# A change to a kernel

A Trainium2 kernel in raw Bass. Each change is traced through the code before it is run; then its result is given, and at the end why.

## The inputs

From the reference program:

~~~python
kernel_name = 'mk_xattn_ffn_d2_seqx_r8_77e9d5'
~~~

The reference program's inputs, by name, type and shape:

~~~text
x: float32 [4, 256, 256]
itok_BxS_13_99985: int32 [4, 256]
ctx_2048: float32 [4, 256, 256]
L0_ffn_weight: bfloat16 [256, 256]
L1_xattn_Wq: float32 [256, 256]
L1_xattn_bq: float32 [256]
L1_xattn_Wkv: float32 [256, 512]
L1_xattn_bkv: float32 [512]
L1_xattn_Wp: float32 [256, 256]
L1_xattn_bp: float32 [256]
L1_ffn_weight: float32 [256, 256]
L1_ffn_bias: float32 [256]
~~~

## The kernel

This version passes the check below. Parts that the changes do not touch are left out, as marked.

~~~python
from contextlib import ExitStack
import concourse.bass as bass
from concourse import mybir
P = 128
F32 = mybir.dt.float32
BF16 = mybir.dt.bfloat16
I16 = mybir.dt.int16
I32 = mybir.dt.int32
F16 = mybir.dt.float16
ALU = mybir.AluOpType
ACT = mybir.ActivationFunctionType
AX = mybir.AxisListType
EPS = 1e-5
ROUND = 1.5 * 2.0 ** 23
E4M3_MAX = 448.0
E4M3_MIN_NORMAL = 2.0 ** -6
# ... lines 17 to 26 stand in the diff
HALF_UNIT = 2.0 ** 24
DIVIDE_AT = 8
def build(nc, x, tok, ctx_in, w8, wq, bq, wkv, bkv, wp, bp, wt, bt, scratch, out):
    T = x.shape[0] * x.shape[1]
    D = x.shape[2]
    NT = T // P
    NK = ctx_in.shape[0] * ctx_in.shape[1]
    KT = NK // P
    E = ctx_in.shape[0]
    C = D // P
    H = 16
    HD = D // H
    NP = H // 2
# ... lines 40 to 48 stand in the diff
        def sb(name, shape, dt=F32):
            return st.enter_context(nc.sbuf_tensor(name, shape, dt))
        def sem(name):
            return st.enter_context(nc.semaphore(name))
        xs = sb("xs", [P, NT, D])
        hs = sb("hs", [P, NT, D])
        tokens = sb("tokens", [P, NT], I32)
        tri = sb("tri", [P, P])
        colsum = sb("colsum", [E * NT, P])
# ... lines 58 to 63 stand in the diff
        expert = sb("expert", [P, 2, NT])
        is_main = sb("is_main", [P, NT])
        not_main = sb("not_main", [P, NT])
        extra = sb("extra", [P, E - 1, NT])
        clamped = sb("clamped", [P, E - 1])
        tile_expert = sb("tile_expert", [P, NT], I32)
# ... lines 70 to 72 left out
        token_of = sb("token_of", [P, NT], I32)
# ... lines 74 to 76 left out
        ctxT = sb("ctxT", [P, C, NK])
        wkv_s = sb("wkv_s", [P, C, 2 * D])
# ... lines 79 to 82 left out
        bkv_b = sb("bkv_b", [P, 2 * D])
# ... lines 84 to 86 left out
        identf = sb("identf", [P, P])
# ... lines 88 to 92 left out
        kv = sb("kv", [P, KT, 2 * D])
        kmax = sb("kmax", [P, KT, H])
        kscale = sb("kscale", [P, KT, H])
        kinv = sb("kinv", [P, KT, H])
        kq = sb("kq", [P, KT, H, HD])
        krest = sb("krest", [P, KT, H, HD])
        ksplit = sb("ksplit", [P, KT * H, 4, HD], BF16)
        keysT = sb("keysT", [P, NP, NK], BF16)
        vmax = sb("vmax", [P, D])
        vmaxT = sb("vmaxT", [P, C])
        vscT = sb("vscT", [P, C])
        vinvT = sb("vinvT", [P, C])
        vdiag = sb("vdiag", [P, C, P])
# ... lines 106 to 121 left out
        stats = sb("stats", [P, NT, 6])
        mv = sb("mv", [P, NT, 2])
        vareps = sb("vareps", [P, NT])
# ... lines 125 to 132 stand in the diff
        hmax1 = sb("hmax1", [P, 1])
        h1 = sb("h1", [1, 2])
# ... lines 135 to 138 left out
        NG = NT // G
        fe = sb("fe", [P, 2, G * D])
# ... lines 141 to 148 stand in the diff
        qinv = sb("qinv", [P, NT, H])
        qint = ksplit[:, :, :, :].rearrange("p (t h) s d -> p t h (s d)", h=H)
        qT = kv[:, :, :].bitcast(BF16).rearrange("p t (j q) -> p t j q", q=P)
# ... lines 152 to 156 left out
        probT = ksplit[:, :, :, :].rearrange("p a s d -> p (a s d)").bitcast(I16).rearrange(
# ... lines 158 to 160 left out
        att = krest[:, :, :, :].rearrange("p t h d -> p t (h d)")
        attT = sb("attT", [P, 2, 2 * C, P])
# ... lines 163 to 191 stand in the diff
        keys_turned = [sem(f"keys_turned{r}") for r in range(KT)]
        vmax_ready, vdiag_ready, vn_ready, vals_ready = sem("vmax_ready"), sem("vdiag_ready"), sem("vn_ready"), sem("vals_ready")
        scaled_wp = sem("scaled_wp")
        hmax_ready, hinv_ready, hdiv_ready = sem("hmax_ready"), sem("hinv_ready"), sem("hdiv_ready")
        h8_ready, h8T_full, h8T_ready = sem("h8_ready"), sem("h8T_full"), sem("h8T_ready")
        o8_full, o8_ready, x2_ready = sem("o8_full"), sem("o8_ready"), sem("x2_ready")
        h3T_full, h3T_ready, q_full, qraw_ready = sem("h3T_full"), sem("h3T_ready"), sem("q_full"), sem("qraw_ready")
        qinv_ready, qint_ready, qcopy_ready = sem("qinv_ready"), sem("qint_ready"), sem("qcopy_ready")
        qT_full, qT_by_act, qT_by_dve = sem("qT_full"), sem("qT_by_act"), sem("qT_by_dve")
        s_full, max_ready, scaled_max, bias_ready = sem("s_full"), sem("max_ready"), sem("scaled_max"), sem("bias_ready")
        exp_done, pv_done = sem("exp_done"), sem("pv_done")
        turned = [sem(f"turned{i}") for i in range(PAIRS)]
        qcur_ready, linv_ready, att_ready, x3b_ready = sem("qcur_ready"), sem("linv_ready"), sem("att_ready"), sem("x3b_ready")
        attT_full, attT_ready, proj_full = sem("attT_full"), sem("attT_ready"), sem("proj_full")
        h4T_full, h4T_ready, tern_full, x4_ready = sem("h4T_full"), sem("h4T_ready"), sem("tern_full"), sem("x4_ready")
        def pair_turned(eng, t, w):
            eng.wait_ge(turned[w % PAIRS], t * (16 * (NP // PAIRS)) + 16 * (w // PAIRS + 1))
        def prob_of(w):
            return (prob_low if w % PAIRS < 2 else prob_high)[:, w % 2, :]
        def before(t, u, d=1):
# ... lines 212 to 223 left out
                body(t, t % NS)
        job_list = [("main", t) for t in range(FIRST_MAINS)] + [("extra", e) for e in range(1, E)]
# ... lines 226 to 232 stand in the diff
        PRODUCT_BANKS = [0, 1, 6, 7]
        block = st.enter_context(nc.Block())
        @block.sync
        def _(sp):
            for g in range(2):
                sp.dma_start(ctx[:, 4 * g:4 * g + 4, :], ctx_v[:, 4 * g:4 * g + 4, :]).then_inc(ld_ctx[g], 16)
            sp.dma_start(wkv_s[:, :, :], wkv.rearrange("(c p) n -> p c n", p=P)).then_inc(ld_wkv, 16)
            sp.dma_start(w8_s[:, :, :], w8.rearrange("(c p) n -> p c n", p=P)).then_inc(ld_w8, 16)
            sp.dma_start(wt_s[:, :, :], wt.rearrange("(c p) n -> p c n", p=P)).then_inc(ld_wt, 16)
            sp.dma_start(wq_s[:, :, :], wq.rearrange("(c p) n -> p c n", p=P)).then_inc(ld_wq, 16)
# ... lines 243 to 252 stand in the diff
                sp.dma_start_transpose(keysT[:, :, r * P:(r + 1) * P],
                                       ksplit[:, r * H:(r + 1) * H, :, :].rearrange("p a s d -> p (a s d)")).then_inc(
                                           keys_turned[r], 16)
            def attention(t, k):
                for w in range(NP):
                    sp.wait_ge(exp_done, count(t, 2 * w + 1))
                    if not (first_tile(t) and w < PAIRS):
                        sp.wait_ge(pv_done, count(*before(t, 2 * w + 1, 2 * PAIRS)))
                    sp.dma_start_transpose(probT[:, w % PAIRS, :, :], prob_of(w)).then_inc(turned[w % PAIRS], 16)
            sp.wait_ge(qT_full, NT)
            tiles(sp, attention)
        @block.gpsimd
        def _(pool):
            n = [0]
            def step(ins):
                n[0] += 1
                ins.then_inc(pool_done, 1)
                pool.wait_ge(pool_done, n[0])
            g = nc.gpsimd
            g.memset(identf[:, :], 0.0).then_inc(consts, 1)
# ... lines 273 to 277 left out
            for m in (identf, identb):
                g.affine_select(out=m[:, :], in_=m[:, :], compare_op=ALU.not_equal, fill=1.0, base=0,
# ... lines 280 to 295 stand in the diff
                if signal is None:
# ... lines 297 to 305 stand in the diff
                g.tensor_copy(extra_h[:, e, :], hs[:, b, :]).then_inc(extra_ready, 1)
                g.tensor_copy(extra_mask[:, e:e + 1], extra[:, e, b].unsqueeze(1)).then_inc(extra_ready, 1)
            g.memset(ksplit[:, :, PARTS, :], 0.0).then_inc(consts, 1)
            k3 = krest[:, :, :, :].rearrange("p r h d -> p (r h) d")
            pool.wait_ge(kround, 2)
            g.tensor_tensor(krest[:, :, :, :], kq[:, :, :, :],
                            kscale[:, :, :].unsqueeze(3).broadcast_to([P, KT, H, HD]), ALU.mult).then_inc(kd_ready, 1)
            pool.wait_ge(khi, 2)
# ... lines 314 to 324 stand in the diff
            for k in range(2):
                pool.wait_ge(sums3_ready, k + 1)
                inverse_root(k * NT // 2, (k + 1) * NT // 2, rstd3)
            def exp_bias(t, u):
# ... lines 329 to 332 left out
                g.tensor_scalar(ebias[:, slot], nmax[:, slot], qcur[:, u:u + 1], LN255,
                                ALU.mult, ALU.add).then_inc(bias_ready, 1)
            def attention(t, k):
# ... lines 336 to 339 left out
                for u in range(H):
                    exp_bias(t, u)
                    if u == H // 2:
                        g.tensor_tensor(xs[:, t, :], xs[:, t, :], bp_b[:, :], ALU.add).then_inc(x3b_ready, 1)
# ... lines 344 to 346 left out
            def fourth_root(g2):
                pool.wait_ge(sums4_ready, g2 + 1)
                inverse_root(G * g2, G * g2 + G, rstd4)
            def scatter_output(g2):
                pool.wait_ge(x4_ready, g2 + 1)
                for t in range(G * g2, G * g2 + G):
# ... lines 353 to 359 stand in the diff
            fourth_root(3)
# ... lines 361 to 363 left out
        @block.scalar
# ... lines 365 to 387 stand in the diff
                             scale=rstd[:, t:t + 1]).then_inc(h2_ready, 1)
            def key_parts(s):
                k3 = krest[:, :, :, :].rearrange("p r h d -> p (r h) d")
                for i, (need, done) in enumerate(((kd_ready, khi), (krest1, kmid))):
                    if s - KEY_PARTS[i] in (0, 1):
                        rows = slice((s - KEY_PARTS[i]) * KT * H // 2, (s - KEY_PARTS[i] + 1) * KT * H // 2)
                        act.wait_ge(need, 1)
# ... lines 395 to 409 stand in the diff
            a.activation(warm[:, 1:2], half[:, 0:1], ACT.Exp).then_inc(act_done, 1)
            act.wait_ge(hinv_ready, 1)
            for g in range(NG):
                hg = hs[:, G * g:G * g + G, :].rearrange("p t d -> p (t d)")
                a.activation(hg, hg, ACT.Copy, scale=hinv[:, 0:1]).then_inc(hdiv_ready, 1)
# ... lines 415 to 420 left out
            def scale_o8(g):
# ... lines 422 to 424 left out
                a.activation(o8[:, g % 2, :], ps[:, g % 2, :], ACT.Copy, scale=sab[:, 0:1]).then_inc(o8_ready, 1)
# ... lines 426 to 430 left out
            def copy_group(g, full, dst, bank, free_after, signal):
                act.wait_ge(full, g + 1)
# ... lines 433 to 447 left out
            def head_exp(t, k, u):
# ... lines 449 to 452 left out
                a.activation(prob_of(w)[:, (u % 2) * NK:(u % 2 + 1) * NK], score_banks(k, u), ACT.Exp,
                             bias=ebias[:, u % 4:u % 4 + 1], scale=qscale[:, t, u:u + 1],
# ... lines 455 to 472 left out
        def _(dve):
            v = nc.vector
            n = [0]
            def step(ins):
                n[0] += 1
                ins.then_inc(dve_done, 1)
                dve.wait_ge(dve_done, n[0])
            dve.wait_ge(ld_tok, 16)
# ... lines 481 to 484 left out
            for e in range(1, E - 1):
                v.tensor_tensor(mask[:, e, :], ge[:, e - 1, :], ge[:, e, :], ALU.subtract)
            v.tensor_copy(mask[:, E - 1, :], ge[:, E - 2, :]).then_inc(mask_ready, 1)
            dve.wait_ge(colsum_full, 1)
            v.tensor_copy(colsum[:, :], ps[0:E * NT, 4, 0:P]).then_inc(colsum_ready, 1)
            dve.wait_ge(ranks_full, 1)
# ... lines 491 to 503 stand in the diff
            step(v.tensor_tensor(not_main[:, :], expert[:, 0, :], expert[:, 1, :], ALU.not_equal))
            step(v.tensor_copy(start_tile[:, :], clamped[:, :]))
            for e in range(1, E):
                v.scalar_tensor_tensor(extra[:, e - 1, :], expert[:, 0, :], float(e), not_main[:, :],
# ... lines 508 to 516 stand in the diff
                dve.wait_ge(wide_full, wide_uses[0])
            def wide_free(ins):
                ins.then_inc(wide_used, 1)
                dve.wait_ge(wide_used, wide_uses[0])
            def fp8_round(t, e, q, signal):
                step(v.tensor_scalar(e.bitcast(I32), t.bitcast(I32), 0x7F800000, None, ALU.bitwise_and))
                step(v.tensor_scalar(e, e, E4M3_MIN_NORMAL, E4M3_ROUND, ALU.max, ALU.mult))
                step(v.tensor_tensor(t, t, e, ALU.add))
                v.tensor_tensor(q, t, e, ALU.subtract).then_inc(signal, 1)
            def weights(r):
                if r == 0:
                    dve.wait_ge(ld_w8, 16)
                    v.tensor_reduce(wamax[:, :], w8_s[:, :, :], AX.XY, ALU.max,
                                    apply_absolute_value=True).then_inc(w_ready, 1)
                if r == 1:
                    wide_wait()
                    wide_free(v.tensor_reduce(w1[:, 0:1], ps[0:1, 5, 0:P], AX.X, ALU.max))
                    v.tensor_scalar(w1[:, 1:2], w1[:, 0:1], 1.0 / E4M3_MAX, 1e-12, ALU.mult, ALU.max).then_inc(w_ready, 1)
                if r == 3:
                    wide_wait()
                    wide_free(v.tensor_copy(w8scale[:, :], ps[:, 5, 0:1]))
                    step(v.reciprocal(w8inv[:, :], w8scale[:, :]))
                    step(v.tensor_scalar(w8t[:, :], w8_s[:, :, :].rearrange("p c n -> p (c n)"), w8inv[:, 0:1], None, ALU.mult))
                    fp8_round(w8t[:, :], w8e[:, :], w8q[:, :, :].rearrange("p c n -> p (c n)"), w_ready)
# ... lines 541 to 582 stand in the diff
                    wide_wait()
                    wide_free(v.tensor_reduce(vmaxT[:, :], ps[:, 7, 0:D].rearrange("p (c q) -> p c q", c=C),
                                              AX.X, ALU.max))
                    step(v.tensor_scalar(vscT[:, :], vmaxT[:, :], 1.0 / 127.0, 1e-8, ALU.mult, ALU.max))
                    step(v.reciprocal(vinvT[:, :], vscT[:, :]))
# ... lines 588 to 594 stand in the diff
                    step(v.tensor_scalar(thr[:, :], thr[:, :], 1.0 / D, 0.7, ALU.mult, ALU.mult))
                    for c in range(C):
                        last = v.tensor_scalar(wlow[:, c, :], wt_s[:, c, :], nthr[:, c:c + 1], None, ALU.is_lt)
                    step(last)
                    for c in range(C):
# ... lines 600 to 614 stand in the diff
                dve.wait_ge(h2_ready, t + 1)
# ... lines 616 to 627 stand in the diff
                kind, which = job_list[j]
                if kind == "extra":
                    dve.wait_ge(extra_ready, 2 * which)
                    row, rows_mask = xs[:, first_tiles[which - 1], :], extra_mask[:, which - 1:which]
                else:
                    row, rows_mask = xs[:, which, :], is_main[:, which:which + 1]
                v.scalar_tensor_tensor(row, y, rows_mask, row, ALU.mult, ALU.add).then_inc(y_added, 1)
                dve.wait_ge(y_added, j + 1)
            def second_sums(t):
                step(v.bn_stats(stats[:, t, :], xs[:, t, :]))
                v.bn_aggr(mv[:, t, :], stats[:, t, :]).then_inc(sums2_ready, 1)
            dve.wait_ge(sched_ready, 1)
            first_tiles = [dve.value_load(start_tile[0:1, e:e + 1], min_val=0, max_val=NT - 1) for e in range(E - 1)]
            for s in range(JOBS + 2):
# ... lines 642 to 648 left out
                    largest_h(t)
# ... lines 650 to 655 stand in the diff
            wide_free(v.tensor_reduce(h1[:, 0:1], ps[0:1, 7, 0:P], AX.X, ALU.max))
            v.tensor_scalar(h1[:, 1:2], h1[:, 0:1], 1.0 / E4M3_MAX, 1e-12, ALU.mult, ALU.max).then_inc(hmax_ready, 1)
            wide_wait()
            wide_free(v.tensor_copy(hscale[:, :], ps[:, 7, 0:1]))
            v.tensor_tensor(sab[:, :], hscale[:, :], w8scale[:, :], ALU.mult)
            v.reciprocal(hinv[:, :], hscale[:, :]).then_inc(hinv_ready, 1)
# ... lines 662 to 721 left out
            for k in range(2):
# ... lines 723 to 729 left out
                part = slice(k * h2, (k + 1) * h2)
# ... lines 731 to 795 left out
        def _(pe):
# ... lines 797 to 800 left out
            pairs = E * NT
            m.matmul(ps[0:pairs, 4, 0:P], masks, onesf[:, :], start=True, stop=True).then_inc(colsum_full, 1)
            m.matmul(ps[:, 5, 0:pairs], tri[:, :], masks, start=True, stop=False)
            pe.wait_ge(colsum_ready, 1)
# ... lines 805 to 817 stand in the diff
                    pe.wait_ge(w_ready, 1)
                    pe.wait_ge(sched_ready, 1)
                    m.transpose(wide[0:1, 0:P], wamax[:, 0:1], identf[:, :]).then_inc(wide_full, 1)
                if r == 2:
                    pe.wait_ge(w_ready, 2)
                    pe.wait_ge(wide_used, 1)
# ... lines 824 to 878 stand in the diff
                        for i in range(C):
# ... lines 880 to 914 stand in the diff
            pe.wait_ge(hmax_ready, NT + 2)
            pe.wait_ge(wide_used, 7)
            m.matmul(ps[:, 7, 0:1], onesf[0:1, :], h1[:, 1:2], start=True, stop=True).then_inc(wide_full, 1)
            pe.wait_ge(wide_used, 8)
# ... lines 919 to 961 left out
            def scores(t, k, u):
                if not (first_tile(t) and u < NS):
                    pe.wait_ge(exp_done, count(*before(t, u, NS)))
                bank = 2 * score_buffer(k, u)
# ... lines 966 to 1046 left out
def kernel(**inputs):
# ... lines 1048 to 1058 left out
    scratch = nc.dram_tensor("scratch", (shape[0] * shape[1], shape[2] + 1), mybir.dt.float32, kind="Internal").ap()
# ... lines 1060 to 1062 left out
~~~

## The check

Each version is built for the chip and then run in the instruction-level simulator with its race detector on. The run must end, and the outputs must be finite and agree with the reference within bounds. A version can fail by a data race, a semaphore race, a deadlock, NaN or inf, wrong values, a read of memory that it has not written, or a refusal by the build. The simulator fills memory that was never written with NaN and refuses most reads of bytes that still belong to an earlier tile.

## Change 1, to the kernel above

~~~diff
--- before.py
+++ after.py
@@ -17,10 +17,12 @@
 E4M3_ROUND = 1.5 * 2.0 ** 20
 LN255 = 5.541263545158426
 VOCAB = 12500
-FIRST_MAINS = 3
+FIRST_MAINS = 5
+EARLY_NORMS = 3
+ROOT_GROUPS = ((0, 1), (1, 3), (3, 5), (5, 7), (7, 8))
 QT_BY_DVE = (5, 7)
-KEY_PARTS = (4, 6)
-NORM_AT = 4
+KEY_PARTS = (8, 11)
+KV_FIRST = 5
 PARTS = 3
 PAIRS = 4
 WEIGH_LAG = 6
@@ -40,9 +42,8 @@
     PER = VOCAB // E
     SCALE = 1.0 / HD ** 0.5
     assert (T, D, NK, E) == (1024, 256, 1024, 4)
-    x_v = x.rearrange("b s d -> (b s) d").rearrange("(p t) d -> p t d", t=NT)
+    x_rows = x.rearrange("b s d -> (b s) d")
     out_rows = out.rearrange("b s d -> (b s) d")
-    sorted_v = scratch.rearrange("(t p) d -> p t d", p=P)
     tok_v = tok.rearrange("b s -> (b s)").rearrange("(p t) -> p t", t=NT)
     ctx_v = ctx_in.rearrange("e r d -> (e r) d").rearrange("(r p) d -> p r d", p=P)
     with ExitStack() as st:
@@ -58,6 +59,15 @@
         ranks = sb("ranks", [P, E, NT])
         dest_f = sb("dest_f", [P, NT])
         dest = sb("dest", [P, NT], I32)
+        dest_lane = sb("dest_lane", [P, NT], I32)
+        dest_tile = sb("dest_tile", [P, NT], I32)
+        token_f = sb("token_f", [P, NT])
+        lane = sb("lane", [P, P], I32)
+        id_parts_i = sb("id_parts_i", [P, NT, 2, NT], I32)
+        id_parts = sb("id_parts", [P, NT, 2, NT])
+        at_lane = sb("at_lane", [P, NT, P], BF16)
+        at_tile = sb("at_tile", [P, NT, NT])
+        ids = sb("ids", [P, NT, 2, NT], BF16)
         starts = sb("starts", [P, E])
         rowid_i = sb("rowid_i", [P, 2, NT], I32)
         rowid = sb("rowid", [P, 2, NT])
@@ -125,8 +135,8 @@
         rstd = sb("rstd", [P, NT])
         nmr = sb("nmr", [P, NT])
         hT = sb("hT", [P, 2, 2 * C, P])
-        zz = sb("zz", [P, 2, D])
         sig = sb("sig", [P, 2, D])
+        square = sb("square", [P, 2, D])
         gu = sb("gu", [P, 2, D])
         guT = sb("guT", [P, 2, C, P])
         hmax = sb("hmax", [P, NT])
@@ -141,8 +151,6 @@
         h8 = sb("h8", [P, 2, G * D], BF16)
         h8T = sb("h8T", [P, 2, G * C, P], BF16)
         o8 = sb("o8", [P, 2, G * D], BF16)
-        record = ksplit[:, :, :, :].rearrange("p a s d -> p (a s d)").bitcast(F32)[:, 0:NT * (D + 1)].rearrange(
-            "p (t d) -> p t d", d=D + 1)
         qraw = kq
         qmax = sb("qmax", [P, NT, H])
         qscale = sb("qscale", [P, NT, H])
@@ -163,29 +171,30 @@
         x4 = vq
         ps = st.enter_context(nc.psum_tensor("ps", [P, 8, 512], F32))
         TRB = [4, 5]
-        KVB = [6, 7, 2, 3]
+        KVB = [6, 7]
         NS = 3
         PV_BANKS = [6, 7, 6]
         ld_ctx = [sem("ld_ctx0"), sem("ld_ctx1")]
-        ld_x, ld_tok, ld_wkv, ld_bkv = sem("ld_x"), sem("ld_tok"), sem("ld_wkv"), sem("ld_bkv")
+        ld_tok, ld_wkv, ld_bkv = sem("ld_tok"), sem("ld_wkv"), sem("ld_bkv")
         ld_w8, ld_wt, ld_wq, ld_wp, ld_b = sem("ld_w8"), sem("ld_wt"), sem("ld_wq"), sem("ld_wp"), sem("ld_b")
-        scattered, ld_sorted, ld_order = sem("scattered"), sem("ld_sorted"), sem("ld_order")
+        gathered = [sem(f"gathered{t}") for t in range(NT)]
         stored = sem("stored")
         consts, idents = sem("consts"), sem("idents")
         dve_done, act_done, pool_done = sem("dve_done"), sem("act_done"), sem("pool_done")
         mask_ready, colsum_full, colsum_ready = sem("mask_ready"), sem("colsum_full"), sem("colsum_ready")
-        ranks_full, dest_ready, rowid_ready = sem("ranks_full"), sem("dest_ready"), sem("rowid_ready")
+        ranks_full, rowid_ready, ids_ready = sem("ranks_full"), sem("rowid_ready"), sem("ids_ready")
+        tokens_full, token_ready = sem("tokens_full"), sem("token_ready")
         sched_ready, extra_ready = sem("sched_ready"), sem("extra_ready")
-        ctxT_full, ctxT_by_dve, ctxT_by_act = sem("ctxT_full"), sem("ctxT_by_dve"), sem("ctxT_by_act")
+        ctxT_full, ctxT_ready = sem("ctxT_full"), sem("ctxT_ready")
         kv_full, kv_ready = sem("kv_full"), sem("kv_ready")
         wide_full, wide_used = sem("wide_full"), sem("wide_used")
         w_ready = sem("w_ready")
-        sums1_ready, rstd_ready, h_ready = sem("sums1_ready"), sem("rstd_ready"), sem("h_ready")
+        sums1_ready, rstd_ready, h_ready, h_late = sem("sums1_ready"), sem("rstd_ready"), sem("h_ready"), sem("h_late")
         sums2_ready, rstd2, h2_ready = sem("sums2_ready"), sem("rstd2"), sem("h2_ready")
         sums3_ready, rstd3, h3_ready = sem("sums3_ready"), sem("rstd3"), sem("h3_ready")
         sums4_ready, rstd4, h4_ready = sem("sums4_ready"), sem("rstd4"), sem("h4_ready")
         hT_full, hT_ready, z_full = sem("hT_full"), sem("hT_ready"), sem("z_full")
-        sig_ready, gu_ready, guT_full, guT_ready = sem("sig_ready"), sem("gu_ready"), sem("guT_full"), sem("guT_ready")
+        gates_ready, gu_ready, guT_full, guT_ready = sem("gates_ready"), sem("gu_ready"), sem("guT_full"), sem("guT_ready")
         y_full, y_added = sem("y_full"), sem("y_added")
         kround, kd_ready, krest1 = sem("kround"), sem("kd_ready"), sem("krest1")
         khi, kmid, klo = sem("khi"), sem("kmid"), sem("klo")
@@ -226,7 +235,12 @@
         job_list += [("main", t) for t in range(FIRST_MAINS, NT)]
         JOBS = len(job_list)
         def sums_step(t):
-            return FIRST_MAINS + E + 1 + t // 2 if t <= FIRST_MAINS else t + E + 1
+            return FIRST_MAINS + E + t // 2
+        def wait_h(eng, t):
+            if t < EARLY_NORMS:
+                eng.wait_ge(h_ready, t + 1)
+            else:
+                eng.wait_ge(h_late, t - EARLY_NORMS + 1)
         def tiles_at(step):
             return [t for t in range(NT) if sums_step(t) == step]
         TURN_BANKS = [4, 5, 2, 3]
@@ -243,10 +257,6 @@
             sp.dma_start(wp_s[:, :, :], wp.rearrange("(c p) n -> p c n", p=P)).then_inc(ld_wp, 16)
             for b_s, b in ((bq_b, bq), (bp_b, bp), (bt_b, bt)):
                 sp.dma_start(b_s[:, :], b.partition_broadcast(P)).then_inc(ld_b, 16)
-            sp.wait_ge(scattered, 16 * NT)
-            sp.dma_start(xs[:, :, :], sorted_v[:, :, 0:D]).then_inc(ld_sorted, 16)
-            sp.dma_start(token_of[:, :].unsqueeze(2), sorted_v[:, :, D:D + 1].bitcast(I32),
-                         allow_slow_non_contiguous=True).then_inc(ld_order, 16)
             sp.wait_ge(consts, 6)
             sp.wait_ge(klo, 1)
             for r in range(KT):
@@ -280,16 +290,17 @@
                                 pattern=[[-1, P]], channel_multiplier=1).then_inc(idents, 1)
             g.affine_select(out=tri[:, :], in_=onesf[:, :], compare_op=ALU.is_gt, fill=0.0, base=0,
                             pattern=[[1, P]], channel_multiplier=-1).then_inc(idents, 1)
-            g.iota(record[:, :, D:D + 1].bitcast(I32), [[1, NT]], base=0, channel_multiplier=NT).then_inc(rowid_ready, 1)
+            g.iota(lane[:, :], [[1, P]], base=0, channel_multiplier=0).then_inc(rowid_ready, 1)
+            g.iota(id_parts_i[:, :, 0, :], [[0, NT], [0, NT]], base=0, channel_multiplier=NT).then_inc(rowid_ready, 1)
+            g.iota(id_parts_i[:, :, 1, :], [[1, NT], [0, NT]], base=0, channel_multiplier=0).then_inc(rowid_ready, 1)
             g.iota(rowid_i[:, 0, :], [[P, NT]], base=0, channel_multiplier=1).then_inc(rowid_ready, 1)
             g.iota(rowid_i[:, 1, :], [[P, NT]], base=0, channel_multiplier=0).then_inc(rowid_ready, 1)
-            pool.wait_ge(rowid_ready, 3)
+            pool.wait_ge(rowid_ready, 5)
+            g.tensor_copy(id_parts[:, :, :, :], id_parts_i[:, :, :, :]).then_inc(rowid_ready, 1)
             g.tensor_copy(rowid[:, :, :], rowid_i[:, :, :]).then_inc(rowid_ready, 1)
-            pool.wait_ge(dest_ready, 1)
-            pool.wait_ge(ld_x, 16)
-            for t in range(NT):
-                g.indirect_dma_start(scratch, bass.IndirectOffsetOnAxis(ap=dest[:, t:t + 1], axis=0),
-                                     record[:, t, :], None).then_inc(scattered, 16)
+            def gather(t):
+                g.indirect_dma_start(xs[:, t, :], None, x_rows,
+                                     bass.IndirectOffsetOnAxis(ap=token_of[:, t:t + 1], axis=0)).then_inc(gathered[t], 16)
             def inverse_root(lo, hi, signal=None):
                 step(g.tensor_scalar(vareps[:, lo:hi], mv[:, lo:hi, 1], EPS, None, ALU.add))
                 root = g.tensor_tensor(rstd[:, lo:hi], vareps[:, lo:hi], half[:, 0:hi - lo], ALU.pow)
@@ -297,9 +308,24 @@
                     step(root)
                 else:
                     root.then_inc(signal, 1)
-            pool.wait_ge(sums1_ready, 1)
-            inverse_root(0, NT, rstd_ready)
-            pool.wait_ge(h_ready, NT)
+            def first_root(lo, hi):
+                pool.wait_ge(sums1_ready, hi)
+                if lo < EARLY_NORMS:
+                    inverse_root(lo, hi, rstd_ready)
+                    return
+                inverse_root(lo, hi)
+                for t in range(lo, hi):
+                    root = g.tensor_scalar(nmr[:, t:t + 1], mv[:, t, 0:1], rstd[:, t:t + 1], -1.0, ALU.mult, ALU.mult)
+                root.then_inc(rstd_ready, 1)
+            pool.wait_ge(token_ready, 1)
+            for t in range(3):
+                gather(t)
+            for k, (lo, hi) in enumerate(ROOT_GROUPS):
+                first_root(lo, hi)
+                for t in range(2 * k + 3, min(2 * k + 5, NT)):
+                    gather(t)
+            for t in range(NT):
+                wait_h(pool, t)
             pool.wait_ge(sched_ready, 1)
             for e in range(E - 1):
                 b = pool.value_load(start_tile[0:1, e:e + 1], min_val=0, max_val=NT - 1)
@@ -314,11 +340,12 @@
             g.tensor_tensor(k3, k3, ksplit[:, :, 0, :], ALU.subtract).then_inc(krest1, 1)
             pool.wait_ge(kmid, 2)
             g.tensor_tensor(ksplit[:, :, 2, :], k3, ksplit[:, :, 1, :], ALU.subtract).then_inc(klo, 1)
-            for t in range(NT):
-                pool.wait_ge(sums2_ready, t + 1)
-                inverse_root(t, t + 1)
-                g.tensor_scalar(nmr[:, t:t + 1], mv[:, t, 0:1], rstd[:, t:t + 1], -1.0,
-                                ALU.mult, ALU.mult).then_inc(rstd2, 1)
+            for t in range(0, NT, 2):
+                pool.wait_ge(sums2_ready, t + 2)
+                inverse_root(t, t + 2)
+                for i in range(t, t + 2):
+                    g.tensor_scalar(nmr[:, i:i + 1], mv[:, i, 0:1], rstd[:, i:i + 1], -1.0,
+                                    ALU.mult, ALU.mult).then_inc(rstd2, 1)
             pool.wait_ge(wide_used, 5)
             g.tensor_tensor(vq[:, :, :], kv[:, :, D:2 * D],
                             vinv[:, :].unsqueeze(1).broadcast_to([P, KT, D]), ALU.mult).then_inc(vn_ready, 1)
@@ -353,7 +380,6 @@
                     g.indirect_dma_start(out_rows, bass.IndirectOffsetOnAxis(ap=token_of[:, t:t + 1], axis=0),
                                          x4[:, t, :], None).then_inc(stored, 16)
             fourth_root(0)
-            pool.wait_ge(ld_order, 16)
             fourth_root(1)
             fourth_root(2)
             scatter_output(0)
@@ -365,23 +391,33 @@
         def _(act):
             a = nc.scalar
             act.dma_start(tokens[:, :], tok_v).then_inc(ld_tok, 16)
-            act.dma_start(record[:, :, 0:D], x_v).then_inc(ld_x, 16)
             act.dma_start(bkv_b[:, :], bkv.partition_broadcast(P)).then_inc(ld_bkv, 16)
             act.wait_ge(consts, 5)
             a.activation(warm[:, 0:1], half[:, 0:1], ACT.Sigmoid).then_inc(act_done, 1)
             for g in range(2):
-                act.wait_ge(ctxT_full, 2 * g + 2)
-                a.copy(ctxT[:, 1, 512 * g:512 * g + 512], ps[:, 2 * g + 1, :]).then_inc(ctxT_by_act, 1)
+                for c in range(C):
+                    act.wait_ge(ctxT_full, 2 * g + c + 1)
+                    a.copy(ctxT[:, c, 512 * g:512 * g + 512], ps[:, 2 * g + c, :]).then_inc(ctxT_ready, 1)
             def copy_hT(j):
                 act.wait_ge(hT_full, j + 1)
                 if j >= 2:
                     act.wait_ge(z_full, j - 1)
                 a.copy(hT[:, j % 2, 0:C, :], ps[:, TRB[0], 0:D].rearrange("p (c q) -> p c q", c=C)).then_inc(hT_ready, 1)
+            def gates(j):
+                act.wait_ge(z_full, j + 1)
+                if j >= 2:
+                    act.wait_ge(gu_ready, j - 1)
+                a.activation(sig[:, j % 2, :], ps[:, j % 2, 0:D], ACT.Sigmoid).then_inc(gates_ready, 1)
+                a.activation(square[:, j % 2, :], ps[:, j % 2, 0:D], ACT.Square).then_inc(gates_ready, 1)
             def copy_guT(j):
                 act.wait_ge(guT_full, j + 1)
                 if j >= 2:
                     act.wait_ge(y_full, j - 1)
                 a.copy(guT[:, j % 2, :, :], ps[:, TRB[1], 0:D].rearrange("p (c q) -> p c q", c=C)).then_inc(guT_ready, 1)
+            def first_norm(t):
+                act.wait_ge(rstd_ready, [k for k, (lo, hi) in enumerate(ROOT_GROUPS) if lo <= t < hi][0] + 1)
+                a.activation(hs[:, t, :], xs[:, t, :], ACT.Identity, bias=nmr[:, t:t + 1],
+                             scale=rstd[:, t:t + 1]).then_inc(h_late, 1)
             def second_norm(t):
                 act.wait_ge(rstd2, t + 1)
                 a.activation(hs[:, t, :], xs[:, t, :], ACT.Identity, bias=nmr[:, t:t + 1],
@@ -395,15 +431,16 @@
                         a.copy(ksplit[:, rows, i, :], k3[:, rows, :]).then_inc(done, 1)
             copy_hT(0)
             for s in range(JOBS + 3):
-                if s + 1 < JOBS:
+                if 1 <= s and s + 1 < JOBS:
                     copy_hT(s + 1)
                 if s < JOBS:
-                    act.wait_ge(z_full, s + 1)
-                    if s >= 2:
-                        act.wait_ge(gu_ready, s - 1)
-                    a.activation(sig[:, s % 2, :], ps[:, s % 2, 0:D], ACT.Sigmoid).then_inc(sig_ready, 1)
+                    gates(s)
+                if s == 0:
+                    copy_hT(1)
                 if 1 <= s <= JOBS:
                     copy_guT(s - 1)
+                for t in ((3,), (4,), (5, 6, 7))[s - 1] if 1 <= s <= 3 else ():
+                    first_norm(t)
                 key_parts(s)
                 for t in tiles_at(s - 1):
                     second_norm(t)
@@ -491,13 +528,25 @@
             step(v.tensor_tensor(ranks[:, :, :], ps[:, 5, 0:E * NT].rearrange("p (e t) -> p e t", e=E), mask[:, :, :],
                                  ALU.mult))
             step(v.tensor_reduce(dest_f[:, :], ranks[:, :, :].rearrange("p e t -> p t e"), AX.X, ALU.add))
-            v.tensor_copy(dest[:, :], dest_f[:, :]).then_inc(dest_ready, 1)
+            step(v.tensor_copy(dest[:, :], dest_f[:, :]))
+            v.tensor_scalar(dest_tile[:, :], dest[:, :], P.bit_length() - 1, None, ALU.arith_shift_right).then_inc(dve_done, 1)
+            n[0] += 1
+            step(v.tensor_scalar(dest_lane[:, :], dest[:, :], P - 1, None, ALU.bitwise_and))
+            dve.wait_ge(rowid_ready, 7)
+            step(v.tensor_tensor(at_tile[:, :, :], lane[:, 0:NT].unsqueeze(1).broadcast_to([P, NT, NT]),
+                                 dest_tile[:, :].unsqueeze(2).broadcast_to([P, NT, NT]), ALU.is_equal))
+            v.tensor_tensor(ids[:, :, :, :], at_tile[:, :, :].unsqueeze(2).broadcast_to([P, NT, 2, NT]),
+                            id_parts[:, :, :, :], ALU.mult).then_inc(ids_ready, 1)
+            v.tensor_tensor(at_lane[:, :, :], lane[:, :].unsqueeze(1).broadcast_to([P, NT, P]),
+                            dest_lane[:, :].unsqueeze(2).broadcast_to([P, NT, P]), ALU.is_equal).then_inc(ids_ready, 1)
             step(v.tensor_copy(starts[:, :], ps[:, 5, E * NT:E * NT + E]))
-            dve.wait_ge(rowid_ready, 4)
             step(v.tensor_scalar(expert[:, :, :], rowid[:, :, :], starts[:, 1:2], None, ALU.is_ge))
             for e in range(2, E):
                 step(v.scalar_tensor_tensor(expert[:, :, :], rowid[:, :, :], starts[:, e:e + 1], expert[:, :, :],
                                             ALU.is_ge, ALU.add))
+            dve.wait_ge(tokens_full, 1)
+            step(v.tensor_reduce(token_f[:, :], ps[:, 4, 0:2 * NT].rearrange("p (i t) -> p t i", i=2), AX.X, ALU.add))
+            v.tensor_copy(token_of[:, :], token_f[:, :]).then_inc(token_ready, 1)
             v.tensor_tensor(is_main[:, :], expert[:, 0, :], expert[:, 1, :], ALU.is_equal)
             v.tensor_copy(tile_expert[:, :], expert[:, 1, :])
             v.tensor_scalar(clamped[:, :], starts[:, 1:E], float(T - 1), None, ALU.min)
@@ -508,9 +557,6 @@
                                        ALU.is_equal, ALU.mult)
             v.tensor_scalar(start_tile[:, :], start_tile[:, :], P.bit_length() - 1, None,
                             ALU.arith_shift_right).then_inc(sched_ready, 1)
-            for g in range(2):
-                dve.wait_ge(ctxT_full, 2 * g + 1)
-                v.tensor_copy(ctxT[:, 0, 512 * g:512 * g + 512], ps[:, 2 * g, :]).then_inc(ctxT_by_dve, 1)
             wide_uses = [0]
             def wide_wait():
                 wide_uses[0] += 1
@@ -541,42 +587,71 @@
                 if r == KT - 1:
                     wide_wait()
                     wide_free(v.tensor_copy(w8T[:, :, :].rearrange("p c n -> p (c n)"),
-                                            ps[:, 5, :].bitcast(BF16)[:, 0:C * D]))
-            def first_norm_sums():
-                dve.wait_ge(ld_sorted, 16)
-                for t in range(NT):
-                    v.bn_stats(stats[:, t, :], xs[:, t, :]).then_inc(dve_done, 1)
-                n[0] += NT
-                dve.wait_ge(dve_done, n[0])
-                for t in range(NT):
-                    last = v.bn_aggr(mv[:, t, :], stats[:, t, :])
-                last.then_inc(sums1_ready, 1)
-            dve.wait_ge(ld_bkv, 16)
-            for r in range(KT):
+                                            ps[:, 7, :].bitcast(BF16)[:, 0:C * D]))
+            def add_kv(r):
                 dve.wait_ge(kv_full, r + 1)
-                v.tensor_tensor(kv[:, r, :], ps[:, KVB[r % 4], :], bkv_b[:, :], ALU.add).then_inc(kv_ready, 1)
-                if r == NORM_AT:
-                    first_norm_sums()
-                weights(r)
-            dve.wait_ge(kv_ready, KT)
-            kk = kv[:, :, 0:D].rearrange("p r (h d) -> p r h d", d=HD)
-            dve.wait_ge(rstd_ready, 1)
-            for t in range(NT):
+                v.tensor_tensor(kv[:, r, :], ps[:, KVB[r % 2], :], bkv_b[:, :], ALU.add).then_inc(kv_ready, 1)
+            def first_sums(t):
+                dve.wait_ge(gathered[t], 16)
+                step(v.bn_stats(stats[:, t, :], xs[:, t, :]))
+                v.bn_aggr(mv[:, t, :], stats[:, t, :]).then_inc(sums1_ready, 1)
+            def first_norm(t):
+                dve.wait_ge(rstd_ready, 1 if t == 0 else 2)
                 v.tensor_scalar(hs[:, t, :], xs[:, t, :], mv[:, t, 0:1], rstd[:, t:t + 1],
                                 ALU.subtract, ALU.mult).then_inc(h_ready, 1)
+            weights(0)
+            dve.wait_ge(ld_bkv, 16)
+            add_kv(0)
+            add_kv(1)
+            first_sums(0)
+            weights(1)
+            add_kv(2)
+            first_sums(1)
+            first_norm(0)
+            add_kv(3)
+            first_sums(2)
+            weights(3)
+            first_norm(1)
+            first_norm(2)
+            add_kv(4)
+            kk = kv[:, :, 0:D].rearrange("p r (h d) -> p r h d", d=HD)
             def background(s):
-                if s == 0:
+                for t in ((3,), (4, 5), (6,), (7,))[s] if s < 4 else ():
+                    first_sums(t)
+                if s < KT - KV_FIRST:
+                    add_kv(s + KV_FIRST)
+                if s == 5:
+                    weights(KT - 1)
+                if s == 3:
+                    dve.wait_ge(kv_ready, KT)
                     step(v.tensor_reduce(kmax[:, :, :], kk, AX.X, ALU.max, apply_absolute_value=True))
                     step(v.tensor_scalar(kscale[:, :, :], kmax[:, :, :], 1.0 / 127.0, 1e-8, ALU.mult, ALU.max))
                     step(v.reciprocal(kinv[:, :, :], kscale[:, :, :]))
-                if s in (1, 2):
-                    part = slice((s - 1) * KT // 2, s * KT // 2)
+                if s in (4, 5):
+                    part = slice((s - 4) * KT // 2, (s - 3) * KT // 2)
                     step(v.tensor_tensor(kq[:, part, :, :], kk[:, part, :, :],
                                          kinv[:, part, :].unsqueeze(3).broadcast_to([P, KT // 2, H, HD]), ALU.mult))
                     k2 = kq[:, part, :, :].rearrange("p r h d -> p (r h d)")
                     v.tensor_scalar(k2, k2, ROUND, ROUND, ALU.add, ALU.subtract).then_inc(kround, 1)
-                if s in (3, 4):
-                    c = s - 3
+                if s in (7, 8):
+                    c = s - 7
+                    v.tensor_reduce(vmax[:, c * P:(c + 1) * P], kv[:, :, D + c * P:D + (c + 1) * P].rearrange("p r c -> p c r"),
+                                    AX.X, ALU.max, apply_absolute_value=True).then_inc(vmax_ready, 1)
+                if s == 6:
+                    weights(KT - 1)
+                if s == 3:
+                    dve.wait_ge(kv_ready, KT)
+                    step(v.tensor_reduce(kmax[:, :, :], kk, AX.X, ALU.max, apply_absolute_value=True))
+                    step(v.tensor_scalar(kscale[:, :, :], kmax[:, :, :], 1.0 / 127.0, 1e-8, ALU.mult, ALU.max))
+                    step(v.reciprocal(kinv[:, :, :], kscale[:, :, :]))
+                if s in (4, 5):
+                    part = slice((s - 4) * KT // 2, (s - 3) * KT // 2)
+                    step(v.tensor_tensor(kq[:, part, :, :], kk[:, part, :, :],
+                                         kinv[:, part, :].unsqueeze(3).broadcast_to([P, KT // 2, H, HD]), ALU.mult))
+                    k2 = kq[:, part, :, :].rearrange("p r h d -> p (r h d)")
+                    v.tensor_scalar(k2, k2, ROUND, ROUND, ALU.add, ALU.subtract).then_inc(kround, 1)
+                if s in (7, 8):
+                    c = s - 7
                     v.tensor_reduce(vmax[:, c * P:(c + 1) * P], kv[:, :, D + c * P:D + (c + 1) * P].rearrange("p r c -> p c r"),
                                     AX.X, ALU.max, apply_absolute_value=True).then_inc(vmax_ready, 1)
                 if s == 6:
@@ -588,7 +663,7 @@
                     for c in range(C):
                         last = v.tensor_scalar(vdiag[:, c, :], identf[:, :], vinvT[:, c:c + 1], None, ALU.mult)
                     last.then_inc(vdiag_ready, 1)
-                if s == 5:
+                if s == 6:
                     dve.wait_ge(ld_wt, 16)
                     step(v.tensor_reduce(thr[:, :], wt_s[:, :, :], AX.X, ALU.add, apply_absolute_value=True))
                     v.tensor_scalar(nthr[:, :], thr[:, :], 1.0 / D, -0.7, ALU.mult, ALU.mult)
@@ -600,15 +675,15 @@
                         last = v.scalar_tensor_tensor(wtern[:, c, :], wt_s[:, c, :], thr[:, c:c + 1], wlow[:, c, :],
                                                       ALU.is_gt, ALU.subtract)
                     last.then_inc(w_ready, 1)
-                if s == 9:
+                if s == JOBS + 1:
                     wide_wait()
                     wide_free(v.tensor_copy(vinv[:, :], ps[:, 7, 0:D]))
-                if s == 8:
+                if s == 11:
                     dve.wait_ge(ld_wp, 16)
                     for c in range(C):
                         last = v.tensor_scalar(wp_s[:, c, :], wp_s[:, c, :], vscT[:, c:c + 1], HALF_UNIT, ALU.mult, ALU.mult)
                     last.then_inc(scaled_wp, 1)
-                if s == JOBS + 1:
+                if s == JOBS + 2:
                     wide_wait()
                     wide_free(v.tensor_copy(wtT[:, :, :].rearrange("p c n -> p (c n)"), ps[:, 7, :]))
             def largest_h(t):
@@ -616,12 +691,10 @@
                 v.tensor_reduce(hmax[:, t:t + 1], hs[:, t, :], AX.X, ALU.max,
                                 apply_absolute_value=True).then_inc(hmax_ready, 1)
             def gate(j):
-                z = ps[:, j % 2, 0:D]
-                dve.wait_ge(sig_ready, j + 1)
-                step(v.tensor_tensor(zz[:, j % 2, :], z, sig[:, j % 2, :], ALU.mult))
+                dve.wait_ge(gates_ready, 2 * j + 2)
                 if j >= 2:
                     dve.wait_ge(guT_full, j - 1)
-                v.tensor_tensor(gu[:, j % 2, :], z, zz[:, j % 2, :], ALU.mult).then_inc(gu_ready, 1)
+                v.tensor_tensor(gu[:, j % 2, :], square[:, j % 2, :], sig[:, j % 2, :], ALU.mult).then_inc(gu_ready, 1)
             def add_expert(j):
                 y = ps[:, 2 + j % 2, 0:D]
                 dve.wait_ge(y_full, j + 1)
@@ -650,6 +723,7 @@
                 background(s)
             for t in tiles_at(JOBS) + tiles_at(JOBS + 1):
                 largest_h(t)
+            background(JOBS + 2)
             dve.wait_ge(hmax_ready, NT)
             v.tensor_reduce(hmax1[:, :], hmax[:, :], AX.X, ALU.max).then_inc(hmax_ready, 1)
             wide_wait()
@@ -805,13 +879,20 @@
             m.matmul(ps[:, 5, 0:pairs], colsum[:, :], tri[0:pairs, 0:pairs], start=False, stop=True)
             m.matmul(ps[:, 5, pairs:pairs + E], colsum[:, :], tri[0:pairs, 0:pairs:NT], start=True,
                      stop=True).then_inc(ranks_full, 1)
-            for g in range(2):
+            def turn_ctx(g):
                 pe.wait_ge(ld_ctx[g], 16)
                 for c in range(C):
                     for r in range(4):
                         last = m.transpose(ps[:, 2 * g + c, r * P:(r + 1) * P], ctx[:, 4 * g + r, c * P:(c + 1) * P],
                                            identf[:, :])
                     last.then_inc(ctxT_full, 1)
+            turn_ctx(0)
+            pe.wait_ge(ids_ready, 2)
+            for t in range(NT):
+                last = m.matmul(ps[:, 4, 0:2 * NT], at_lane[:, t, :], ids[:, t, :, :].rearrange("p i t -> p (i t)"),
+                                start=(t == 0), stop=(t == NT - 1))
+            last.then_inc(tokens_full, 1)
+            turn_ctx(1)
             def weights(r):
                 wide = ps[:, 5, :]
                 if r == 1:
@@ -824,55 +905,80 @@
                     m.matmul(wide[:, 0:1], onesf[0:1, :], w1[:, 1:2], start=True, stop=True).then_inc(wide_full, 1)
                 if r == KT - 1:
                     pe.wait_ge(w_ready, 3)
+                    pe.wait_ge(kv_ready, KT)
                     pe.wait_ge(wide_used, 2)
                     for c in range(C):
                         for i in range(C):
-                            last = m.transpose(wide.bitcast(BF16)[:, i * D + c * P:i * D + (c + 1) * P],
+                            last = m.transpose(ps[:, 7, :].bitcast(BF16)[:, i * D + c * P:i * D + (c + 1) * P],
                                                w8q[:, c, i * P:(i + 1) * P], identb[:, :])
                     last.then_inc(wide_full, 1)
-            pe.wait_ge(ctxT_by_dve, 2)
-            pe.wait_ge(ctxT_by_act, 2)
             pe.wait_ge(ld_wkv, 16)
-            for r in range(KT):
-                if r >= 4:
-                    pe.wait_ge(kv_ready, r - 3)
+            def keys_values(r):
+                pe.wait_ge(ctxT_ready, 4 if r >= 4 else 2)
+                if r >= 2:
+                    pe.wait_ge(kv_ready, r - 1)
                 for c in range(C):
-                    last = m.matmul(ps[:, KVB[r % 4], :], ctxT[:, c, r * P:(r + 1) * P], wkv_s[:, c, :],
+                    last = m.matmul(ps[:, KVB[r % 2], :], ctxT[:, c, r * P:(r + 1) * P], wkv_s[:, c, :],
                                     start=(c == 0), stop=(c == C - 1))
                 last.then_inc(kv_full, 1)
-                weights(r)
             def expert_hT(j):
                 kind, which = job_list[j]
                 if kind == "extra":
                     pe.wait_ge(extra_ready, 2 * which - 1)
                     h = extra_h[:, which - 1, :]
                 else:
-                    pe.wait_ge(h_ready, which + 1)
+                    wait_h(pe, which)
                     h = hs[:, which, :]
                 if j >= 1:
                     pe.wait_ge(hT_ready, j)
                 for c in range(C):
                     last = m.transpose(ps[:, TRB[0], c * P:(c + 1) * P], h[:, c * P:(c + 1) * P], identf[:, :])
                 last.then_inc(hT_full, 1)
-            def expert_product(j, bank, lhs, full):
+            def expert_of(j):
                 kind, which = job_list[j]
-                e = which if kind == "extra" else tile_experts[which]
+                return which if kind == "extra" else tile_experts[which]
+            def expert_z(j):
+                pe.wait_ge(hT_ready, j + 1)
+                if j >= 2:
+                    pe.wait_ge(gates_ready, 2 * (j - 1))
                 for c in range(C):
-                    last = m.matmul(ps[:, bank, 0:D], lhs[:, c, :], ctxT_e[:, c, e, :], start=(c == 0), stop=(c == C - 1))
-                last.then_inc(full, 1)
+                    last = m.matmul(ps[:, j % 2, 0:D], hT[:, j % 2, c, :], ctxT_e[:, c, expert_of(j), :],
+                                    start=(c == 0), stop=(c == C - 1))
+                last.then_inc(z_full, 1)
+            def expert_gu(j):
+                pe.wait_ge(gu_ready, j + 1)
+                if j >= 1:
+                    pe.wait_ge(guT_ready, j)
+                else:
+                    pe.wait_ge(wide_used, 2)
+                for c in range(C):
+                    last = m.transpose(ps[:, TRB[1], c * P:(c + 1) * P], gu[:, j % 2, c * P:(c + 1) * P], identf[:, :])
+                last.then_inc(guT_full, 1)
+            def expert_y(j):
+                pe.wait_ge(guT_ready, j + 1)
+                if j >= 2:
+                    pe.wait_ge(y_added, j - 1)
+                for c in range(C):
+                    last = m.matmul(ps[:, 2 + j % 2, 0:D], guT[:, j % 2, c, :], ctxT_e[:, c, expert_of(j), :],
+                                    start=(c == 0), stop=(c == C - 1))
+                last.then_inc(y_full, 1)
             def background(s):
-                if s == 5:
+                if s < KT - KV_FIRST:
+                    keys_values(s + KV_FIRST)
+                if s == 4:
+                    weights(KT - 1)
+                if s == 9:
                     pe.wait_ge(vmax_ready, 2)
                     for c in range(C):
                         last = m.transpose(ps[:, 7, c * P:(c + 1) * P], vmax[:, c * P:(c + 1) * P], identf[:, :])
                     last.then_inc(wide_full, 1)
-                if s == 7:
+                if s == 11:
                     pe.wait_ge(vdiag_ready, 1)
                     pe.wait_ge(wide_used, 4)
                     for c in range(C):
                         last = m.matmul(ps[:, 7, c * P:(c + 1) * P], onesf[:, :], vdiag[:, c, :], start=True, stop=True)
                     last.then_inc(wide_full, 1)
-                if s == JOBS + 1:
+                if s == JOBS + 2:
                     pe.wait_ge(w_ready, 4)
                     pe.wait_ge(wide_used, 5)
                     for c in range(C):
@@ -880,35 +986,28 @@
                             last = m.transpose(ps[:, 7, i * D + c * P:i * D + (c + 1) * P],
                                                wtern[:, c, i * P:(i + 1) * P], identf[:, :])
                     last.then_inc(wide_full, 1)
-            def expert_gu(j):
-                pe.wait_ge(gu_ready, j + 1)
-                if j >= 1:
-                    pe.wait_ge(guT_ready, j)
-                else:
-                    pe.wait_ge(wide_used, 3)
-                for c in range(C):
-                    last = m.transpose(ps[:, TRB[1], c * P:(c + 1) * P], gu[:, j % 2, c * P:(c + 1) * P], identf[:, :])
-                last.then_inc(guT_full, 1)
+            for r in range(KV_FIRST - 1):
+                keys_values(r)
+                if r in (1, 2):
+                    weights(r)
             ctxT_e = ctxT[:, :, :].rearrange("p c (e d) -> p c e d", e=E)
             pe.wait_ge(sched_ready, 1)
             tile_experts = [pe.value_load(tile_expert[0:1, t:t + 1], min_val=0, max_val=E - 1) for t in range(NT)]
             expert_hT(0)
+            keys_values(KV_FIRST - 1)
             for s in range(JOBS + 2):
+                if 1 <= s and s + 1 < JOBS:
+                    expert_hT(s + 1)
                 if s < JOBS:
-                    pe.wait_ge(hT_ready, s + 1)
-                    if s >= 2:
-                        pe.wait_ge(gu_ready, s - 1)
-                    expert_product(s, s % 2, hT[:, s % 2, 0:C, :], z_full)
+                    expert_z(s)
+                if s == 0:
+                    expert_hT(1)
                 if 1 <= s <= JOBS:
                     expert_gu(s - 1)
-                if s + 1 < JOBS:
-                    expert_hT(s + 1)
                 if s >= 2:
-                    pe.wait_ge(guT_ready, s - 1)
-                    if s >= 4:
-                        pe.wait_ge(y_added, s - 3)
-                    expert_product(s - 2, 2 + s % 2, guT[:, s % 2, :, :], y_full)
+                    expert_y(s - 2)
                 background(s)
+            background(JOBS + 2)
             pe.wait_ge(hmax_ready, NT + 1)
             pe.wait_ge(wide_used, 6)
             m.transpose(ps[0:1, 7, 0:P], hmax1[:, 0:1], identf[:, :]).then_inc(wide_full, 1)
~~~

### Trace

1. The hunks in order.
   - Constants: FIRST_MAINS 5, EARLY_NORMS 3, ROOT_GROUPS, KEY_PARTS (8, 11), KV_FIRST 5.
   - Views: `x_rows` replaces `x_v` and `sorted_v`.
   - Buffers: the `dest_lane` to `ids` set is added, `square` replaces `zz`, `record` goes.
   - Banks: KVB shrinks to [6, 7].
   - Semaphores: `gathered[t]`, `h_late`, `ids_ready`, `tokens_full`, `token_ready`, `gates_ready`, `ctxT_ready`.
   - SP: the sorted loads go.
   - Pool: iotas, gathers, `first_root`, paired second roots.
   - ACT: all ctxT copies, `gates`, `first_norm`.
   - DVE: id arithmetic, `add_kv`, `first_sums`, a rewritten `background`, `gate`.
   - PE: `turn_ctx`, the token matmuls in bank 4, `keys_values`, `expert_z`/`expert_gu`/`expert_y`, and `background` renumbered.

2. Token ids. Are the ids exact in BF16? `id_parts` holds 8p (at most 1016, that is 127 times 8) and t (at most 7). Both fit in 8 significant bits. The matmul over `t` starts at t=0 and stops at NT-1 in bank 4, columns 0:16. It waits `ids_ready` 2, and `colsum_ready` has already covered the DVE read of bank 4. DVE reads it after `tokens_full`. `rowid_ready` reaches 7 by five iotas and two copies, and DVE waits 7. Pool gathers only after `token_ready`. This closes.

3. Start of the pipeline. PE `keys_values(0)` and `(1)` fill banks 6 and 7. r=2 waits `kv_ready` 1 and r=3 waits 2. `weights(1)` and `weights(2)` give `wide_full` 1 and 2. DVE runs `weights(0)`, `add_kv(0)`, `add_kv(1)`, `first_sums(0)`, then `weights(1)`, and uses those signals in order. `expert_hT(0)` needs `h_ready` 1, which comes from `first_norm(0)` after root group (0,1). No cycle appears. r=4 waits `ctxT_ready` 4, so banks 2 and 3 are drained before y uses them.

4. Late norms. ACT `first_norm(3)` at s=1 waits `rstd_ready` 3, needing `sums1_ready` 5. DVE `background(1)` gives sums 4 and 5. At s=3 tiles 5, 6, 7 need groups (5,7) and (7,8), and so `sums1_ready` 8, given by `background(3)`. PE `expert_hT(3)` is at s=2 and `expert_hT(4)` at s=3, each after the ACT step that norms it. This closes, so execution reaches s=4 and s=5.

5. DVE `background`. Does each block appear once? It does not. `if s == 3:` (kmax), `if s in (4, 5):` (kq) and `if s in (7, 8):` (vmax) each stand twice. `weights(KT - 1)` is under `s == 5` and again under `s == 6`.

6. Effect on `kround`. At s=4 the first copy computes kq rows 0:4 and ends `v.tensor_scalar(k2, k2, ROUND, ROUND, ...).then_inc(kround, 1)`, so `kround` is 1. The second copy at s=4 has the same `part = slice(0, 4)` and raises it to 2. At s=5 rows 4:8 are computed twice, raising it to 3 and 4.
   Pool has `pool.wait_ge(kround, 2)` and then reads all of `kq[:, :, :, :]`. The threshold used to mean that both halves were done. It now means that rows 0:4 were done twice.

7. Does some other edge order Pool's read after DVE's s=5 writes? Before it Pool waits for `wait_h` over all tiles (satisfied through ACT s=3) and `sched_ready`, and issues its own extra copies. None follows DVE s=5. `kd_ready` comes after the read. Rows 4:8 are therefore written by DVE with nothing ordering them against Pool's read.

8. Do the two come near each other in time? Job 5 is ("extra", 1), and its transpose on PE waits `extra_ready` 1 from Pool. The gate call itself is in left-out lines, but if it precedes `background(5)`, the kq work at s=5 follows Pool's first extra copy by a chain of transpose, copy, matmul and gates. In the same span Pool does two more extras and the `ksplit` memset, then starts a 2048-element multiply over kq. The accesses fall close together. If Pool is first it also reads unwritten rows, but the unordered pair exists either way.

9. A second hazard at s=4. The first copy's rounding writes k2 with only a `kround` increment and no DVE wait. The second copy's `tensor_tensor` then writes the same kq bytes. The Trainium skill warns that DVE's DRAIN is no data-visibility fence for a same-engine read-after-write; for this write-after-write it does not say. This is only a supporting doubt.

10. The wide handshake. DVE uses: r=1 is use 1, r=3 is use 2, `weights(KT-1)` at s=5 is use 3. PE gives the third `wide_full` in `background(4)`, after `w_ready` 3 and `kv_ready` 8. At s=6 the repeated `weights(KT - 1)` waits `wide_full` 4. PE's fourth is the vmax transpose at s=9, behind `pe.wait_ge(vmax_ready, 2)`. `vmax_ready` is raised by DVE only at s=7 and s=8. DVE stops at s=6 and PE cannot pass s=9: a certain deadlock if execution gets that far.

11. Remaining places. The `weights(KT-1)` transposes now go to bank 7, behind `kv_ready` KT, so the last kv read is done. `gates` rewrites `sig` and `square` only after `gu_ready` j-1. `expert_z` reuses a bank after `gates_ready` 2(j-1), which covers both activations of job j-2. `gu` is rewritten after `guT_full` j-1. These close.

12. Weighing. The pasted duplicate gives two faults. The kq race opens when `kround` reaches 2 at s=4, and its other side is the DVE write at s=5. The wide deadlock binds DVE only at s=6. Both sides of the race can run before the deadlock: Pool needs nothing from s=6. With the race detector on, the unordered kq accesses should be reported first. The hang is the alternative should the detector credit Pool's wait with the later increments.

Verdict before the run: it fails with a data race (chance of passing: 1 in 100).

### Result

The version failed with a data race.

~~~text
RaceCondition: Single-core race (core 0)
WRITE(kq) without proper synchronization with prior op WRITE(kq) which is DVE instruction #84, but this WRITE is only synchronized with DVE instructions through #83.
Prior Instruction I-1649 : DVE TensorScalarPtr wait:S[dve_done]>=34 out=[dt.float32@kq_set:[[2048, 128], [1, 1024]]] in=[dt.float32@kq_set:[[2048, 128], [1, 1024]], 12582912, 12582912] op0=AluOpType.add reverse0=False op1=AluOpType.subtract reverse1=False apply_transpose=False is_tensor_scalar_addr=False is_scalar_tensor_tensor=False is_tensor_tensor_scan=False negate_second_output=False  update:S[kround]++1
Current Instruction I-1650 : DVE TensorTensor out=[dt.float32@kq_set:[[2048, 128], [1, 1024]]] in=[dt.float32@kv_set:[[4096, 128], [512, 4], [1, 256]], dt.float32@kinv_set:[[128, 128], [1, 64], [0, 16]]] op=AluOpType.mult  update:S[dve_done]++1
~~~

## Trying a fix

Steps 5 and 9: I-1649 rounds `kq` rows 0:4, signalling only `kround`; I-1650 is the second copy's multiply, ordered through #83, not #84. One copy must go. Two stale steps also need mending: `vmaxT` at `s == 6`, and `KEY_PARTS` 11, too late for `second_norm`.

~~~diff
--- before.py
+++ after.py
@@ -22,5 +22,5 @@
 ROOT_GROUPS = ((0, 1), (1, 3), (3, 5), (5, 7), (7, 8))
 QT_BY_DVE = (5, 7)
-KEY_PARTS = (8, 11)
+KEY_PARTS = (7, 9)
 KV_FIRST = 5
 PARTS = 3
@@ -638,22 +638,5 @@
                     v.tensor_reduce(vmax[:, c * P:(c + 1) * P], kv[:, :, D + c * P:D + (c + 1) * P].rearrange("p r c -> p c r"),
                                     AX.X, ALU.max, apply_absolute_value=True).then_inc(vmax_ready, 1)
-                if s == 6:
-                    weights(KT - 1)
-                if s == 3:
-                    dve.wait_ge(kv_ready, KT)
-                    step(v.tensor_reduce(kmax[:, :, :], kk, AX.X, ALU.max, apply_absolute_value=True))
-                    step(v.tensor_scalar(kscale[:, :, :], kmax[:, :, :], 1.0 / 127.0, 1e-8, ALU.mult, ALU.max))
-                    step(v.reciprocal(kinv[:, :, :], kscale[:, :, :]))
-                if s in (4, 5):
-                    part = slice((s - 4) * KT // 2, (s - 3) * KT // 2)
-                    step(v.tensor_tensor(kq[:, part, :, :], kk[:, part, :, :],
-                                         kinv[:, part, :].unsqueeze(3).broadcast_to([P, KT // 2, H, HD]), ALU.mult))
-                    k2 = kq[:, part, :, :].rearrange("p r h d -> p (r h d)")
-                    v.tensor_scalar(k2, k2, ROUND, ROUND, ALU.add, ALU.subtract).then_inc(kround, 1)
-                if s in (7, 8):
-                    c = s - 7
-                    v.tensor_reduce(vmax[:, c * P:(c + 1) * P], kv[:, :, D + c * P:D + (c + 1) * P].rearrange("p r c -> p c r"),
-                                    AX.X, ALU.max, apply_absolute_value=True).then_inc(vmax_ready, 1)
-                if s == 6:
+                if s == 10:
                     wide_wait()
                     wide_free(v.tensor_reduce(vmaxT[:, :], ps[:, 7, 0:D].rearrange("p (c q) -> p c q", c=C),
~~~

Single blocks restore `kround` 2 and `vmax_ready` 2. PE transposes `vmax` at s=9, so DVE reads it at 10, before `vdiag_ready` at 11. ACT's `second_norm(0)` at s=10 needs `rstd2`, which Pool raises only after `kmid` 2; parts at 7, 8, 9 and 10 supply it, where 11 and 12 would deadlock. Wide uses then pair up in order. Left-out lines, likely running `gate` before `background`, remain the risk. Chance of passing: 82 in 100.

The patched version passed the check.

The run confirms that the patch cures the reported fault without added waits, though it was not run on a chip. This run tests removing the repeat, moving `vmaxT` to `s == 10` and `KEY_PARTS = (7, 9)` together, so it proves neither retiming alone. The patch gives up the change's values `(8, 11)`. The forecast guessed at left-out lines for `gate` before `background`. No other printed place needs mending.

## Why change 1 failed

The deciding rule comes from the message: on DVE, a same-engine overwrite needs a wait that covers the earlier writer, or an explicit drain. Before the change the block ran once for each of two disjoint halves, so nothing overwrote a rounding unwaited.

By the printed code (not run), a chip would meet `kround` 2 before rows 4:8 exist, and DVE waiting at s = 6 for a `wide_full` that needs `vmax_ready` 2, raised only from s = 7.

The trace in hindsight. The pasted block was found, but the wrong pair was ranked first. Step 5 decided the case by spotting the repeat. Step 9 described the reported pair exactly, then called it "only a supporting doubt"; it is the reported fault. Step 12 said of the kq race that "its other side is the DVE write at s=5"; in the reported race both sides are DVE writes, adjacent, likely at s = 4. The result settles step 9's doubt for the checker only. The Pool race and the deadlock of step 10 were not run.

Step 10 named only the repeated `weights(KT - 1)`; the `vmaxT` block under `if s == 6:` also waits there for a `wide_full` that PE sends at s = 9, so deleting the repeat alone would have left a deadlock. The trace also did not follow `KEY_PARTS` (8, 11): by the printed code ACT's `second_norm(0)` at s = 10 waits for `rstd2`, which Pool raises after `kmid` 2, and ACT gives that only at s = 12. The patched version has none of these. Step 8's timing leaned on left-out lines.

To carry over. When a change renumbers the steps of a staged `background` function, check that each block appears once, and check any repeated in-place block for an unwaited overwrite of its own last output before looking for cross-engine pairs. Then check, on every engine, that the step that satisfies each wait can be reached without first passing that wait; a later step number on another engine is a reason to look, not a fault by itself.
